# A change to a kernel

A Trainium2 kernel in raw Bass. Each change is traced through the code before it is run; then its result is given, and at the end why.

## The inputs

From the reference program:

~~~python
kernel_name = 'mk_xattn_ffn_d2_seqx_r8_77e9d5'
~~~

The reference program's inputs, by name, type and shape:

~~~text
x: float32 [4, 256, 256]
itok_BxS_13_99985: int32 [4, 256]
ctx_2048: float32 [4, 256, 256]
L0_ffn_weight: bfloat16 [256, 256]
L1_xattn_Wq: float32 [256, 256]
L1_xattn_bq: float32 [256]
L1_xattn_Wkv: float32 [256, 512]
L1_xattn_bkv: float32 [512]
L1_xattn_Wp: float32 [256, 256]
L1_xattn_bp: float32 [256]
L1_ffn_weight: float32 [256, 256]
L1_ffn_bias: float32 [256]
~~~

## The kernel

This version passes the check below. Parts that the changes do not touch are left out, as marked.

~~~python
from contextlib import ExitStack
import concourse.bass as bass
from concourse import mybir
P = 128
F32 = mybir.dt.float32
BF16 = mybir.dt.bfloat16
I16 = mybir.dt.int16
I32 = mybir.dt.int32
F16 = mybir.dt.float16
U8 = mybir.dt.uint8
ALU = mybir.AluOpType
ACT = mybir.ActivationFunctionType
AX = mybir.AxisListType
EPS = 1e-5
ROUND = 1.5 * 2.0 ** 23
E4M3_MAX = 448.0
E4M3_MIN_NORMAL = 2.0 ** -6
E4M3_ROUND = 1.5 * 2.0 ** 20
E4M3_SHIFT = 2.0 ** 20
LN255 = 5.541263545158426
VOCAB = 12500
FIRST_MAINS = 3
QT_BANK = 5
KEY_PARTS = (4, 6)
NORM_AT = 4
PARTS = 3
PAIRS = 4
PT = 4
UNPACK_LAG = 6
WEIGH_LAG = 7
FILLERS = 4
BIAS_AT = 9
HALF_UNIT = 2.0 ** 24
DIVIDE_AT = 9
TURN_AT = 9
COPY_AT = 10
PROJECT_AT = 11
ADD_AT = 15
UNITS = ((0, 1), (2, 3), (4, 5), (6,), (7,))
ROOTS = ((0, 2), (2, 4), (4, 7), (7, 8))
BY_ACT = 2
def build(nc, x, tok, ctx_in, w8, wq, bq, wkv, bkv, wp, bp, wt, bt, scratch, out):
    T = x.shape[0] * x.shape[1]
    D = x.shape[2]
    NT = T // P
    NK = ctx_in.shape[0] * ctx_in.shape[1]
    KT = NK // P
    E = ctx_in.shape[0]
    C = D // P
    H = 16
    HD = D // H
    NP = H // 2
    PER = VOCAB // E
    SCALE = 1.0 / HD ** 0.5
    assert (T, D, NK, E) == (1024, 256, 1024, 4)
    x_v = x.rearrange("b s d -> (b s) d").rearrange("(p t) d -> p t d", t=NT)
# ... lines 57 to 60 left out
    with ExitStack() as st:
        def sb(name, shape, dt=F32):
            return st.enter_context(nc.sbuf_tensor(name, shape, dt))
        def sem(name):
            return st.enter_context(nc.semaphore(name))
        xs = sb("xs", [P, NT, D])
        hs = sb("hs", [P, NT, D])
        tokens = sb("tokens", [P, NT], I32)
# ... lines 69 to 96 left out
        bq_b = sb("bq_b", [P, D])
        bp_b = sb("bp_b", [P, D])
        bt_b = sb("bt_b", [P, D])
        identf = sb("identf", [P, P])
        identb = sb("identb", [P, P], BF16)
        onesf = sb("onesf", [P, P])
# ... lines 103 to 151 left out
        G = 2
        NG = NT // G
# ... lines 154 to 168 left out
        PW = NK + NK // 2
# ... lines 170 to 179 left out
        ps = st.enter_context(nc.psum_tensor("ps", [P, 8, 512], F32))
        TRB = [4, 5]
        KVB = [6, 7, 2, 3]
        NS = 3
        PV_BANKS = [6, 7]
        ld_ctx = [sem("ld_ctx0"), sem("ld_ctx1")]
        ld_x, ld_tok, ld_wkv, ld_bkv = sem("ld_x"), sem("ld_tok"), sem("ld_wkv"), sem("ld_bkv")
        ld_w8, ld_wt, ld_wq, ld_wp, ld_b = sem("ld_w8"), sem("ld_wt"), sem("ld_wq"), sem("ld_wp"), sem("ld_b")
        scattered, ld_sorted, ld_order = sem("scattered"), sem("ld_sorted"), sem("ld_order")
        stored = sem("stored")
# ... lines 190 to 204 left out
        y_full, y_added = sem("y_full"), sem("y_added")
        kround, kd_ready, krest1 = sem("kround"), sem("kd_ready"), sem("krest1")
        khi, kmid, klo = sem("khi"), sem("kmid"), sem("klo")
        keys_zeroed = sem("keys_zeroed")
        keys_turned = [sem(f"keys_turned{r}") for r in range(KT)]
        vmax_ready, vdiag_ready, vn_ready, vals_ready = sem("vmax_ready"), sem("vdiag_ready"), sem("vn_ready"), sem("vals_ready")
        scaled_wp = sem("scaled_wp")
        hmax_ready, hinv_ready, hdiv_ready, fe_ready = sem("hmax_ready"), sem("hinv_ready"), sem("hdiv_ready"), sem("fe_ready")
        sab_ready, zeros_ready, nmr3_ready, qdiv_ready = sem("sab_ready"), sem("zeros_ready"), sem("nmr3_ready"), sem("qdiv_ready")
        h8_ready, h8T_full, h8T_ready = sem("h8_ready"), sem("h8T_full"), sem("h8T_ready")
        o8_full, o8_ready, x2_ready = sem("o8_full"), sem("o8_ready"), sem("x2_ready")
        h3T_full, h3T_ready, q_full, qraw_ready = sem("h3T_full"), sem("h3T_ready"), sem("q_full"), sem("qraw_ready")
        qinv_ready, qint_ready, qcopy_ready = sem("qinv_ready"), sem("qint_ready"), sem("qcopy_ready")
        qT_full, qT_by_act = sem("qT_full"), sem("qT_by_act")
        q_turned = [sem(f"q_turned{t}") for t in range(NT)]
        s_full, max_ready, scaled_max, bias_ready = sem("s_full"), sem("max_ready"), sem("scaled_max"), sem("bias_ready")
        exp_done, unpacked, pv_done = sem("exp_done"), sem("unpacked"), sem("pv_done")
        turned = [sem(f"turned{i}") for i in range(PAIRS)]
        linv_ready, att_ready, x3b_ready = sem("linv_ready"), sem("att_ready"), sem("x3b_ready")
        attT_full, attT_ready, proj_full, x3_ready = sem("attT_full"), sem("attT_ready"), sem("proj_full"), sem("x3_ready")
        unpacked_last = sem("unpacked_last")
        h4T_full, h4T_ready, tern_full, x4_ready = sem("h4T_full"), sem("h4T_ready"), sem("tern_full"), sem("x4_ready")
        def pair_turned(eng, t, w):
            eng.wait_ge(turned[w % PAIRS], t * (16 * (NP // PAIRS)) + 16 * (w // PAIRS + 1))
        def prob_of(w):
            return (prob_low if w % PAIRS < 2 else prob_high)[:, w % 2, :]
        def before(t, u, d=1):
            return (t, u - d) if u >= d else (t - 1, u - d + H)
        def count(t, u):
            return t * H + (u + 1)
        def first_tile(t):
            return t == 0
        def score_buffer(k, u):
            return (k * H + u) % NS
        def score_banks(k, u):
            first = 2 * score_buffer(k, u)
            return ps[:, first:first + 2, :].rearrange("p a n -> p (a n)")
        def tiles(engine, body):
            for t in range(NT):
                body(t, t % NS)
        job_list = [("main", t) for t in range(FIRST_MAINS)] + [("extra", e) for e in range(1, E)]
        job_list += [("main", t) for t in range(FIRST_MAINS, NT)]
        JOBS = len(job_list)
        def sums_step(t):
            return FIRST_MAINS + E + 1 + t // 2 if t <= FIRST_MAINS else t + E + 1
        def tiles_at(step):
            return [t for t in range(NT) if sums_step(t) == step]
        TURN_BANKS = [4, 5, 2, 3, 4]
        PRODUCT_BANKS = [0, 1, 0, 1, 5]
        block = st.enter_context(nc.Block())
        @block.sync
        def _(sp):
            for g in range(2):
                sp.dma_start(ctx[:, 4 * g:4 * g + 4, :], ctx_v[:, 4 * g:4 * g + 4, :]).then_inc(ld_ctx[g], 16)
            sp.dma_start(wkv_s[:, :, :], wkv.rearrange("(c p) n -> p c n", p=P)).then_inc(ld_wkv, 16)
            sp.dma_start(w8_s[:, :, :], w8.rearrange("(c p) n -> p c n", p=P)).then_inc(ld_w8, 16)
            sp.dma_start(wt_s[:, :, :], wt.rearrange("(c p) n -> p c n", p=P)).then_inc(ld_wt, 16)
            sp.dma_start(wq_s[:, :, :], wq.rearrange("(c p) n -> p c n", p=P)).then_inc(ld_wq, 16)
            sp.dma_start(wp_s[:, :, :], wp.rearrange("(c p) n -> p c n", p=P)).then_inc(ld_wp, 16)
            for b_s, b in ((bq_b, bq), (bp_b, bp), (bt_b, bt)):
                sp.dma_start(b_s[:, :], b.partition_broadcast(P)).then_inc(ld_b, 16)
            sp.wait_ge(scattered, 16 * NT)
            sp.dma_start(xs[:, :, :], sorted_v[:, :, 0:D]).then_inc(ld_sorted, 16)
            sp.dma_start(token_of[:, :].unsqueeze(2), sorted_v[:, :, D:D + 1].bitcast(I32),
                         allow_slow_non_contiguous=True).then_inc(ld_order, 16)
            sp.wait_ge(consts, 6)
            sp.wait_ge(klo, 1)
            for r in range(KT):
                for a in range(2):
                    sp.dma_start_transpose(keysT[:, a, :, r * P:(r + 1) * P],
                                           ksplit[:, r * H:(r + 1) * H, :, :].rearrange("p a s d -> p (a s d)")).then_inc(
                                               keys_turned[r], 16)
            sp.wait_ge(zeros_ready, 1)
            for i in range(2):
                for r in range(i * KT // 2, (i + 1) * KT // 2):
                    sp.wait_ge(keys_turned[r], 32)
                for a in range(2):
                    other = slice(P // 2, P) if a == 0 else slice(0, P // 2)
                    sp.dma_start(keysT[other, a, :, i * NK // 2:(i + 1) * NK // 2],
                                 zeros[other, :].unsqueeze(1).broadcast_to([P // 2, NP, NK // 2])).then_inc(keys_zeroed, 16)
            def attention(t, k):
                for w in range(NP):
                    sp.wait_ge(exp_done, count(t, 2 * w + 1))
                    if not (first_tile(t) and w < PAIRS):
                        sp.wait_ge(pv_done, count(*before(t, 2 * w + 1, 2 * PAIRS)))
                    else:
                        for i in range(max(1, w * PW // NK), (w * PW + PW - 1) // NK + 1):
                            sp.wait_ge(q_turned[i], 16)
                    sp.dma_start_transpose(rawT[:, w % PAIRS, :, :], prob_of(w)).then_inc(turned[w % PAIRS], 16)
            sp.wait_ge(vals_ready, 1)
            for t in range(1, NT):
                sp.wait_ge(qint_ready, (1, 3)[t // (NT // 2)])
                sp.wait_ge(qcopy_ready, (2, 3)[t // (NT // 2)])
                sp.dma_start_transpose(qT[:, t, :, :], qint[:, t, :, :].rearrange("p h x -> p (h x)")).then_inc(q_turned[t], 16)
            sp.wait_ge(qT_full, 1)
            tiles(sp, attention)
        @block.gpsimd
        def _(pool):
            n = [0]
            def step(ins):
                n[0] += 1
                ins.then_inc(pool_done, 1)
                pool.wait_ge(pool_done, n[0])
            g = nc.gpsimd
            g.memset(identf[:, :], 0.0).then_inc(consts, 1)
            g.memset(identb[:, :], 0.0).then_inc(consts, 1)
            g.memset(onesf[:, :], 1.0).then_inc(consts, 1)
            g.memset(half[:, :], -0.5).then_inc(consts, 1)
            g.memset(zeros[:, :].bitcast(F32), 0.0).then_inc(zeros_ready, 1)
# ... lines 314 to 330 left out
            def inverse_root(lo, hi, signal=None):
                step(g.tensor_scalar(vareps[:, lo:hi], mv[:, lo:hi, 1], EPS, None, ALU.add))
                root = g.tensor_tensor(rstd[:, lo:hi], vareps[:, lo:hi], half[:, 0:hi - lo], ALU.pow)
                if signal is None:
                    step(root)
                else:
                    root.then_inc(signal, 1)
# ... lines 338 to 365 left out
            for k in range(2):
                part = slice(k * NT // 2, (k + 1) * NT // 2)
                pool.wait_ge(qdiv_ready, k + 1)
                g.tensor_scalar(qscale[:, part, :], qdiv[:, part, :], SCALE, None, ALU.mult).then_inc(qinv_ready, 1)
            def exp_bias(t, u):
                pool.wait_ge(max_ready, count(t, u))
                if not (first_tile(t) and u < 4):
                    pool.wait_ge(exp_done, count(*before(t, u, 4)))
                slot = slice(u % 4, u % 4 + 1)
                g.tensor_scalar(ebias[:, slot], nmax[:, slot], qscale[:, t, u:u + 1], LN255,
                                ALU.mult, ALU.add).then_inc(bias_ready, 1)
            def unpack(t, u):
                w, half_of = u // 2, u % 2
                if half_of == 0:
                    pair_turned(pool, t, w)
                    if not (first_tile(t) and u < 2 * PT):
                        pool.wait_ge(pv_done, count(*before(t, u, 2 * PT)))
                part = slice(half_of * KT // 4, (half_of + 1) * KT // 4)
                g.tensor_copy(byteT[:, w % PT, part, :, :],
                              rawT[:, w % PAIRS, part, :].bitcast(U8).rearrange(
                                  "p b (q j) -> p b j q", j=2)).then_inc(unpacked, 1)
            def attention(t, k):
                for u in range(H):
                    exp_bias(t, u)
                    if not (first_tile(t) and u < UNPACK_LAG):
                        unpack(*before(t, u, UNPACK_LAG))
                    if u in (BIAS_AT, BIAS_AT + 1):
                        part = slice((u - BIAS_AT) * P, (u - BIAS_AT + 1) * P)
                        g.tensor_tensor(xs[:, t, part], xs[:, t, part], bp_b[:, part], ALU.add).then_inc(x3b_ready, 1)
            pool.wait_ge(ld_b, 48)
            pool.wait_ge(h3_ready, NT)
            pool.wait_ge(qinv_ready, 2)
            tiles(pool, attention)
            def fourth_root(i):
                pool.wait_ge(sums4_ready, ROOTS[i][1])
                inverse_root(*ROOTS[i], rstd4)
            def scatter_output(i):
                pool.wait_ge(x4_ready, i + 1)
                for t in UNITS[i]:
                    g.indirect_dma_start(out_rows, bass.IndirectOffsetOnAxis(ap=token_of[:, t:t + 1], axis=0),
                                         x4[:, t, :], None).then_inc(stored, 16)
            fourth_root(0)
            for u in range(H - UNPACK_LAG, H - 2 * BY_ACT):
                unpack(NT - 1, u)
            fourth_root(1)
            fourth_root(2)
            pool.wait_ge(ld_order, 16)
            scatter_output(0)
            scatter_output(1)
            fourth_root(3)
            for i in range(2, len(UNITS)):
                scatter_output(i)
            pool.wait_ge(stored, 16 * NT)
        @block.scalar
        def _(act):
# ... lines 421 to 426 left out
            for g in range(2):
                act.wait_ge(ctxT_full, 2 * g + 2)
                a.copy(ctxT[:, 1, 512 * g:512 * g + 512], ps[:, 2 * g + 1, :]).then_inc(ctxT_by_act, 1)
            def copy_hT(j):
                act.wait_ge(hT_full, j + 1)
                if j >= 2:
                    act.wait_ge(z_full, j - 1)
                a.copy(hT[:, j % 2, 0:C, :], ps[:, TRB[0], 0:D].rearrange("p (c q) -> p c q", c=C)).then_inc(hT_ready, 1)
            def copy_guT(j):
                act.wait_ge(guT_full, j + 1)
                if j >= 2:
                    act.wait_ge(y_full, j - 1)
                a.copy(guT[:, j % 2, :, :], ps[:, TRB[1], 0:D].rearrange("p (c q) -> p c q", c=C)).then_inc(guT_ready, 1)
            def second_norm(t):
                act.wait_ge(rstd2, t + 1)
                a.activation(hs[:, t, :], xs[:, t, :], ACT.Identity, bias=nmr[:, t:t + 1],
                             scale=rstd[:, t:t + 1]).then_inc(h2_ready, 1)
            def key_parts(s):
                k3 = krest[:, :, :, :].rearrange("p r h d -> p (r h) d")
                for i, (need, done) in enumerate(((kd_ready, khi), (krest1, kmid))):
                    if s - KEY_PARTS[i] in (0, 1):
                        rows = slice((s - KEY_PARTS[i]) * KT * H // 2, (s - KEY_PARTS[i] + 1) * KT * H // 2)
                        act.wait_ge(need, 1)
                        a.copy(ksplit[:, rows, i, :], k3[:, rows, :]).then_inc(done, 1)
            copy_hT(0)
            for s in range(JOBS + 3):
# ... lines 453 to 470 left out
            def copy_h8(g):
                act.wait_ge(h8T_full, g + 1)
                if g >= 2:
                    act.wait_ge(o8_full, g - 1)
                a.copy(h8T[:, g % 2, :, :].rearrange("p c q -> p (c q)"),
                       ps[:, 6 + g % 2, :].bitcast(BF16)[:, 0:G * D]).then_inc(h8T_ready, 1)
            def scale_o8(g):
                act.wait_ge(o8_full, g + 1)
                if g >= 2:
                    act.wait_ge(x2_ready, g - 1)
                else:
                    act.wait_ge(sab_ready, 1)
                a.activation(o8[:, g % 2, :], ps[:, g % 2, :], ACT.Copy, scale=sab[:, 0:1]).then_inc(o8_ready, 1)
# ... lines 484 to 488 left out
            def copy_group(g, full, dst, bank, free_after, signal):
                act.wait_ge(full, g + 1)
                if g >= 2:
                    act.wait_ge(free_after, g - 1)
                a.copy(dst[:, g % 2, :, :].rearrange("p c q -> p (c q)"), ps[:, bank, :]).then_inc(signal, 1)
            def third_norm(k):
                act.wait_ge(nmr3_ready, k + 1)
                for t in range(k * NT // 2, (k + 1) * NT // 2):
                    a.activation(hs[:, t, :], xs[:, t, :], ACT.Identity, bias=nmr[:, t:t + 1],
                                 scale=rstd[:, t:t + 1]).then_inc(h3_ready, 1)
            third_norm(0)
# ... lines 500 to 504 left out
            for k in range(2):
                rows = slice(k * NT // 2 * H, (k + 1) * NT // 2 * H)
                act.wait_ge(qint_ready, 1 + k)
                for i in range(1 + k, PARTS):
                    a.copy(ksplit[:, rows, i, :], ksplit[:, rows, 0, :]).then_inc(qcopy_ready, 1)
                if k == 0:
                    act.wait_ge(qT_full, 1)
                    a.copy(qT[:, 0, :, :].rearrange("p j q -> p (j q)"), ps[:, QT_BANK, :].bitcast(BF16)).then_inc(qT_by_act, 1)
            def head_exp(t, k, u):
                w = u // 2
                act.wait_ge(bias_ready, count(t, u))
                if u % 2 == 0 and not (first_tile(t) and w < PAIRS):
                    pair_turned(act, *((t, w - PAIRS) if w >= PAIRS else (t - 1, w - PAIRS + NP)))
                if u % 2 == 0:
                    probs = prob_of(w)[:, 0:NK // 2].bitcast(U8).rearrange("p (b q j) -> p b q j", q=P, j=2)
                    s_in = score_banks(k, u).rearrange("p (b j q) -> p b q j", j=2, q=P)
                else:
                    probs, s_in = prob_of(w)[:, NK // 2:PW], score_banks(k, u)
                a.activation(probs, s_in, ACT.Exp,
                             bias=ebias[:, u % 4:u % 4 + 1], scale=qscale[:, t, u:u + 1],
                             accum_out=lsum[:, t, u:u + 1]).then_inc(exp_done, 1)
            def copy_att(t):
                act.wait_ge(attT_full, t + 1)
                if t >= 2:
                    act.wait_ge(proj_full, t - 1)
                a.copy(attT[:, t % 2, :, :].rearrange("p c q -> p (c q)"),
                       ps[:, PV_BANKS[t % 2], 0:D]).then_inc(attT_ready, 1)
            def attention(t, k):
                for u in range(H):
                    head_exp(t, k, u)
                    if u == COPY_AT and not first_tile(t):
                        copy_att(t - 1)
            tiles(act, attention)
            def copy_h4(i):
                act.wait_ge(h4T_full, i + 1)
                if i >= 2:
                    act.wait_ge(tern_full, i - 1)
                n4 = len(UNITS[i]) * C
                a.copy(hT[:, i % 2, 0:n4, :].rearrange("p c q -> p (c q)"),
                       ps[:, TURN_BANKS[i], 0:n4 * P]).then_inc(h4T_ready, 1)
            def unpack_last(w):
                pair_turned(act, NT - 1, w)
                act.wait_ge(pv_done, count(NT - 1, 2 * w - 2 * PT))
                a.copy(byteT[:, w % PT, :, :, :],
                       rawT[:, w % PAIRS, 0:KT // 2, :].bitcast(U8).rearrange("p b (q j) -> p b j q", j=2)).then_inc(unpacked_last, 1)
            unpack_last(NP - 2)
            copy_h4(0)
            unpack_last(NP - 1)
            copy_h4(1)
            copy_att(NT - 1)
            for i in range(2, len(UNITS)):
                copy_h4(i)
        @block.vector
        def _(dve):
            v = nc.vector
            n = [0]
            def step(ins):
                n[0] += 1
                ins.then_inc(dve_done, 1)
                dve.wait_ge(dve_done, n[0])
            dve.wait_ge(ld_tok, 16)
            for e in range(1, E):
                last = v.tensor_scalar(ge[:, e - 1, :], tokens[:, :], float(PER * e), None, ALU.is_ge)
            step(last)
            v.tensor_scalar(mask[:, 0, :], ge[:, 0, :], -1.0, 1.0, ALU.mult, ALU.add)
            for e in range(1, E - 1):
                v.tensor_tensor(mask[:, e, :], ge[:, e - 1, :], ge[:, e, :], ALU.subtract)
            v.tensor_copy(mask[:, E - 1, :], ge[:, E - 2, :]).then_inc(mask_ready, 1)
            dve.wait_ge(colsum_full, 1)
            v.tensor_copy(colsum[:, :], ps[0:E * NT, 4, 0:P]).then_inc(colsum_ready, 1)
            dve.wait_ge(ranks_full, 1)
            step(v.tensor_tensor(ranks[:, :, :], ps[:, 5, 0:E * NT].rearrange("p (e t) -> p e t", e=E), mask[:, :, :],
                                 ALU.mult))
            step(v.tensor_reduce(dest_f[:, :], ranks[:, :, :].rearrange("p e t -> p t e"), AX.X, ALU.add))
            v.tensor_copy(dest[:, :], dest_f[:, :]).then_inc(dest_ready, 1)
            step(v.tensor_copy(starts[:, :], ps[:, 5, E * NT:E * NT + E]))
            dve.wait_ge(rowid_ready, 4)
            step(v.tensor_scalar(expert[:, :, :], rowid[:, :, :], starts[:, 1:2], None, ALU.is_ge))
            for e in range(2, E):
                step(v.scalar_tensor_tensor(expert[:, :, :], rowid[:, :, :], starts[:, e:e + 1], expert[:, :, :],
                                            ALU.is_ge, ALU.add))
            v.tensor_tensor(is_main[:, :], expert[:, 0, :], expert[:, 1, :], ALU.is_equal)
            v.tensor_copy(tile_expert[:, :], expert[:, 1, :])
# ... lines 588 to 599 left out
            def wide_wait():
                wide_uses[0] += 1
                dve.wait_ge(wide_full, wide_uses[0])
            def wide_free(ins):
                ins.then_inc(wide_used, 1)
                dve.wait_ge(wide_used, wide_uses[0])
            def fp8_round(t, e, q, signal):
                step(v.tensor_scalar(e.bitcast(I32), t.bitcast(I32), 0x7F800000, None, ALU.bitwise_and))
                step(v.tensor_scalar(e, e, E4M3_MIN_NORMAL, E4M3_ROUND, ALU.max, ALU.mult))
                step(v.tensor_tensor(t, t, e, ALU.add))
                v.tensor_tensor(q, t, e, ALU.subtract).then_inc(signal, 1)
            def weights(r):
                if r == 0:
                    dve.wait_ge(ld_w8, 16)
                    v.tensor_reduce(wamax[:, :], w8_s[:, :, :], AX.XY, ALU.max,
                                    apply_absolute_value=True).then_inc(w_ready, 1)
                if r == 1:
                    wide_wait()
# ... lines 618 to 629 left out
            def first_norm_sums():
                dve.wait_ge(ld_sorted, 16)
                for t in range(NT):
                    v.bn_stats(stats[:, t, :], xs[:, t, :]).then_inc(dve_done, 1)
                n[0] += NT
                dve.wait_ge(dve_done, n[0])
                for t in range(NT):
                    last = v.bn_aggr(mv[:, t, :], stats[:, t, :])
                last.then_inc(sums1_ready, 1)
            dve.wait_ge(ld_bkv, 16)
            for r in range(KT):
                dve.wait_ge(kv_full, r + 1)
                v.tensor_tensor(kv[:, r, :], ps[:, KVB[r % 4], :], bkv_b[:, :], ALU.add).then_inc(kv_ready, 1)
                if r == NORM_AT:
                    first_norm_sums()
# ... lines 645 to 651 left out
            def background(s):
# ... lines 653 to 656 left out
                if s in (1, 2):
# ... lines 658 to 660 left out
                    k2 = kq[:, part, :, :].rearrange("p r h d -> p (r h d)")
                    v.tensor_scalar(k2, k2, ROUND, ROUND, ALU.add, ALU.subtract).then_inc(kround, 1)
                if s in (3, 4):
                    c = s - 3
                    v.tensor_reduce(vmax[:, c * P:(c + 1) * P], kv[:, :, D + c * P:D + (c + 1) * P].rearrange("p r c -> p c r"),
                                    AX.X, ALU.max, apply_absolute_value=True).then_inc(vmax_ready, 1)
                if s == 6:
                    wide_wait()
# ... lines 669 to 698 left out
            def largest_h(t):
                dve.wait_ge(h2_ready, t + 1)
                v.tensor_reduce(hmax[:, t:t + 1], hs[:, t, :], AX.X, ALU.max,
                                apply_absolute_value=True).then_inc(hmax_ready, 1)
            def gate(j):
                z = ps[:, j % 2, 0:D]
                dve.wait_ge(sig_ready, j + 1)
                step(v.tensor_tensor(zz[:, j % 2, :], z, sig[:, j % 2, :], ALU.mult))
                if j >= 2:
                    dve.wait_ge(guT_full, j - 1)
                v.tensor_tensor(gu[:, j % 2, :], z, zz[:, j % 2, :], ALU.mult).then_inc(gu_ready, 1)
            def add_expert(j):
                y = ps[:, 2 + j % 2, 0:D]
                dve.wait_ge(y_full, j + 1)
                kind, which = job_list[j]
                if kind == "extra":
                    dve.wait_ge(extra_ready, 2 * which)
                    row, rows_mask = xs[:, first_tiles[which - 1], :], extra_mask[:, which - 1:which]
                else:
                    row, rows_mask = xs[:, which, :], is_main[:, which:which + 1]
                v.scalar_tensor_tensor(row, y, rows_mask, row, ALU.mult, ALU.add).then_inc(y_added, 1)
                dve.wait_ge(y_added, j + 1)
            def second_sums(t):
                step(v.bn_stats(stats[:, t, :], xs[:, t, :]))
                v.bn_aggr(mv[:, t, :], stats[:, t, :]).then_inc(sums2_ready, 1)
# ... lines 724 to 746 left out
            def tokens_of(a, g):
                return a[:, G * g:G * g + G, :].rearrange("p t d -> p (t d)")
            def take_exponent(g):
                dve.wait_ge(fe_ready, g + 1)
                e = fe[:, g, :].bitcast(I32)
                v.tensor_scalar(e, e, 0x7F800000, 0x00400000, ALU.bitwise_and, ALU.bitwise_or).then_inc(dve_done, 1)
                n[0] += 1
            def add_unit(g):
                dve.wait_ge(hdiv_ready, g + 1)
                v.scalar_tensor_tensor(tokens_of(hs, g), fe[:, g, :], E4M3_MIN_NORMAL * E4M3_ROUND, tokens_of(hs, g),
                                       ALU.max, ALU.add).then_inc(dve_done, 1)
                n[0] += 1
            def subtract_unit(g):
                if g >= 2:
                    dve.wait_ge(h8T_full, g - 1)
                v.scalar_tensor_tensor(h8[:, g % 2, :], fe[:, g, :], E4M3_MIN_NORMAL * E4M3_ROUND, tokens_of(hs, g),
                                       ALU.max, ALU.subtract).then_inc(h8_ready, 1)
# ... lines 764 to 774 left out
            def norm_tiles(lo, hi, signal):
                for t in range(lo, hi):
                    v.tensor_scalar(hs[:, t, :], xs[:, t, :], mv[:, t, 0:1], rstd[:, t:t + 1],
                                    ALU.subtract, ALU.mult).then_inc(signal, 1)
            def group_sums(g):
                for t in range(G * g, G * g + G):
                    v.bn_stats(stats[:, t, :], xs[:, t, :]).then_inc(dve_done, 1)
                n[0] += G
                dve.wait_ge(dve_done, n[0])
                for t in range(G * g, G * g + G):
                    last = v.bn_aggr(mv[:, t, :], stats[:, t, :])
                return last
            def negative_means(k):
                part = slice(k * NT // 2, (k + 1) * NT // 2)
                dve.wait_ge(rstd3, k + 1)
                v.scalar_tensor_tensor(nmr[:, part], mv[:, part, 0], -1.0, rstd[:, part],
                                       ALU.mult, ALU.mult).then_inc(nmr3_ready, 1)
            for g in range(NG):
                dve.wait_ge(o8_ready, g + 1)
                v.tensor_tensor(tokens_of(xs, g), tokens_of(xs, g), o8[:, g % 2, :], ALU.add).then_inc(x2_ready, 1)
                dve.wait_ge(x2_ready, g + 1)
                last = group_sums(g)
# ... lines 797 to 801 left out
            dve.wait_ge(vn_ready, 1)
            v.tensor_scalar(vals[:, :, :], vq[:, :, :], ROUND, ROUND, ALU.add, ALU.subtract).then_inc(vals_ready, 1)
            def head_max(t, k, u):
                dve.wait_ge(s_full, count(t, u))
                if not (first_tile(t) and u < 4):
                    dve.wait_ge(bias_ready, count(*before(t, u, 4)))
                v.tensor_reduce(nmax[:, u % 4:u % 4 + 1], score_banks(k, u), AX.X, ALU.max,
                                negate=True).then_inc(max_ready, 1)
            dve.wait_ge(ld_b, 48)
            bq_g = bq_b[:, :].unsqueeze(1).broadcast_to([P, G, D])
            for k in range(2):
                for g in range(k * NG // 2, (k + 1) * NG // 2):
                    dve.wait_ge(q_full, g + 1)
                    v.tensor_tensor(qraw[:, G * g:G * g + G, :, :].rearrange("p t h d -> p t (h d)"),
                                    ps[:, 4 + g, :].rearrange("p (t d) -> p t d", d=D), bq_g,
                                    ALU.add).then_inc(qraw_ready, 1)
                dve.wait_ge(qraw_ready, (k + 1) * NG // 2)
                h2 = NT // 2
                part = slice(k * h2, (k + 1) * h2)
                step(v.tensor_reduce(qmax[:, part, :], qraw[:, part, :, :], AX.X, ALU.max, apply_absolute_value=True))
                v.tensor_scalar(qdiv[:, part, :], qmax[:, part, :], 1.0 / 127.0, 1e-8 / SCALE, ALU.mult, ALU.max).then_inc(qdiv_ready, 1)
                dve.wait_ge(qdiv_ready, k + 1)
                step(v.reciprocal(qinv[:, part, :], qdiv[:, part, :]))
                step(v.tensor_tensor(qraw[:, part, :, :], qraw[:, part, :, :],
                                     qinv[:, part, :].unsqueeze(3).broadcast_to([P, h2, H, HD]), ALU.mult))
                if k == 0:
                    for r in range(KT):
                        dve.wait_ge(keys_turned[r], 32)
                for i in range(1 + k):
                    v.tensor_scalar(ksplit[:, k * h2 * H:(k + 1) * h2 * H, i, :],
                                    qraw[:, part, :, :].rearrange("p t h d -> p (t h) d"), ROUND, ROUND,
                                    ALU.add, ALU.subtract).then_inc(qint_ready, 1)
            def invert_sums(t):
                dve.wait_ge(exp_done, count(t, H - 1))
                v.reciprocal(linv[:, :], lsum[:, t, :]).then_inc(linv_ready, 1)
            def add_projection(t):
                dve.wait_ge(proj_full, t + 1)
                dve.wait_ge(x3b_ready, 2 * t + 2)
                v.tensor_tensor(xs[:, t, :], ps[:, PV_BANKS[t % 2], D:2 * D], xs[:, t, :], ALU.add).then_inc(x3_ready, 1)
            def divide(t, k):
                dve.wait_ge(linv_ready, t + 1)
                dve.wait_ge(pv_done, count(t, H - 1))
                v.tensor_tensor(att[:, t, :].rearrange("p (h d) -> p h d", d=HD),
                                ps[:, PV_BANKS[t % 2], 0:D].rearrange("p (h d) -> p h d", d=HD),
                                linv[:, :].unsqueeze(2).broadcast_to([P, H, HD]), ALU.mult).then_inc(att_ready, 1)
            def attention(t, k):
                for u in range(H):
                    head_max(t, k, u)
                    if u == 1 and not first_tile(t):
                        invert_sums(t - 1)
                    if u == DIVIDE_AT and not first_tile(t):
                        divide(t - 1, k - 1)
                    if u == ADD_AT and not first_tile(t):
                        add_projection(t - 1)
            tiles(dve, attention)
            def unit(a, i):
                return a[:, UNITS[i][0]:UNITS[i][-1] + 1, :].rearrange("p t d -> p (t d)")
            def fourth_sums(lo, hi):
                for t in range(lo, hi):
                    v.bn_stats(stats[:, t, :], xs[:, t, :]).then_inc(dve_done, 1)
                n[0] += hi - lo
                dve.wait_ge(dve_done, n[0])
                for t in range(lo, hi):
                    v.bn_aggr(mv[:, t, :], stats[:, t, :]).then_inc(sums4_ready, 1)
            def fourth_norm(i):
                dve.wait_ge(rstd4, [k for k, (lo, hi) in enumerate(ROOTS) if lo <= UNITS[i][0] < hi][0] + 1)
                norm_tiles(UNITS[i][0], UNITS[i][-1] + 1, h4_ready)
            def output_base(i):
                step(v.tensor_tensor(x4[:, UNITS[i][0]:UNITS[i][-1] + 1, :], xs[:, UNITS[i][0]:UNITS[i][-1] + 1, :],
                                     bt_b[:, :].unsqueeze(1).broadcast_to([P, len(UNITS[i]), D]), ALU.add))
            def add_ternary(i):
                dve.wait_ge(tern_full, i + 1)
                v.tensor_tensor(unit(x4, i), ps[:, PRODUCT_BANKS[i], 0:len(UNITS[i]) * D], unit(x4, i), ALU.add).then_inc(x4_ready, 1)
            last_tile = NT - 1
            dve.wait_ge(x3_ready, NT - 1)
            fourth_sums(0, 2)
            fourth_sums(2, 4)
            fourth_norm(0)
            fourth_sums(4, 7)
            invert_sums(last_tile)
            fourth_norm(1)
            output_base(0)
            output_base(1)
            add_ternary(0)
            fourth_norm(2)
            divide(last_tile, last_tile)
            add_ternary(1)
            output_base(2)
            fourth_norm(3)
            add_projection(last_tile)
            dve.wait_ge(x3_ready, NT)
            fourth_sums(last_tile, NT)
            output_base(3)
            add_ternary(2)
            fourth_norm(4)
            output_base(4)
            for i in range(3, len(UNITS)):
                add_ternary(i)
        @block.tensor
        def _(pe):
            m = nc.tensor
            pe.wait_ge(idents, 3)
            def keep_warm(n, bank):
                for i in range(n):
                    m.transpose(ps[:, bank, :].bitcast(BF16)[:, i % 8 * P:(i % 8 + 1) * P], identb[:, :], identb[:, :])
            pe.wait_ge(mask_ready, 1)
            masks = mask[:, :, :].rearrange("p e t -> p (e t)")
            pairs = E * NT
            m.matmul(ps[0:pairs, 4, 0:P], masks, onesf[:, :], start=True, stop=True).then_inc(colsum_full, 1)
            m.matmul(ps[:, 5, 0:pairs], tri[:, :], masks, start=True, stop=False)
            pe.wait_ge(colsum_ready, 1)
            m.matmul(ps[:, 5, 0:pairs], colsum[:, :], tri[0:pairs, 0:pairs], start=False, stop=True)
            m.matmul(ps[:, 5, pairs:pairs + E], colsum[:, :], tri[0:pairs, 0:pairs:NT], start=True,
                     stop=True).then_inc(ranks_full, 1)
            for g in range(2):
                pe.wait_ge(ld_ctx[g], 16)
                for c in range(C):
                    for r in range(4):
                        last = m.transpose(ps[:, 2 * g + c, r * P:(r + 1) * P], ctx[:, 4 * g + r, c * P:(c + 1) * P],
                                           identf[:, :])
                    last.then_inc(ctxT_full, 1)
            def weights(r):
                wide = ps[:, 5, :]
                if r == 1:
                    pe.wait_ge(w_ready, 1)
                    pe.wait_ge(sched_ready, 1)
                    m.transpose(wide[0:1, 0:P], wamax[:, 0:1], identf[:, :]).then_inc(wide_full, 1)
                if r == 2:
                    pe.wait_ge(w_ready, 2)
                    pe.wait_ge(wide_used, 1)
                    m.matmul(wide[:, 0:1], onesf[0:1, :], w1[:, 1:2], start=True, stop=True).then_inc(wide_full, 1)
                if r == KT - 1:
                    pe.wait_ge(w_ready, 3)
# ... lines 935 to 964 left out
            def expert_product(j, bank, lhs, full):
                kind, which = job_list[j]
                e = which if kind == "extra" else tile_experts[which]
                for c in range(C):
                    last = m.matmul(ps[:, bank, 0:D], lhs[:, c, :], ctxT_e[:, c, e, :], start=(c == 0), stop=(c == C - 1))
                last.then_inc(full, 1)
# ... lines 971 to 990 left out
            def expert_gu(j):
                pe.wait_ge(gu_ready, j + 1)
                if j >= 1:
                    pe.wait_ge(guT_ready, j)
                else:
                    pe.wait_ge(wide_used, 3)
                for c in range(C):
                    last = m.transpose(ps[:, TRB[1], c * P:(c + 1) * P], gu[:, j % 2, c * P:(c + 1) * P], identf[:, :])
                last.then_inc(guT_full, 1)
# ... lines 1000 to 1026 left out
            pe.wait_ge(wide_used, 6)
            m.transpose(ps[0:1, 7, 0:P], hmax1[:, 0:1], identf[:, :]).then_inc(wide_full, 1)
            pe.wait_ge(hmax_ready, NT + 2)
            pe.wait_ge(wide_used, 7)
            m.matmul(ps[:, 7, 0:2], onesf[0:1, :], h1[:, 1:3], start=True, stop=True).then_inc(wide_full, 1)
            pe.wait_ge(sab_ready, 1)
            for g in range(3):
# ... lines 1034 to 1036 left out
            def h8_turn(g):
                pe.wait_ge(h8_ready, g + 1)
                if g >= 2:
                    pe.wait_ge(h8T_ready, g - 1)
                h8t = ps[:, 6 + g % 2, :].bitcast(BF16)
                for c in range(G * C):
                    last = m.transpose(h8t[:, c * P:(c + 1) * P], h8[:, g % 2, c * P:(c + 1) * P], identb[:, :])
                last.then_inc(h8T_full, 1)
            def h8_product(g):
                pe.wait_ge(h8T_ready, g + 1)
                if g >= 2:
                    pe.wait_ge(o8_ready, g - 1)
                for i in range(G):
                    for c in range(C):
                        last = m.matmul(ps[:, g % 2, i * D:(i + 1) * D], h8T[:, g % 2, i * C + c, :], w8T[:, c, :],
                                        start=(c == 0), stop=(c == C - 1))
                last.then_inc(o8_full, 1)
# ... lines 1054 to 1063 left out
            def turn_group(g, src, bank, need, full):
                pe.wait_ge(need, G * g + G)
                for t in range(G * g, G * g + G):
                    for c in range(C):
                        k = (t % G) * C + c
                        last = m.transpose(ps[:, bank, k * P:(k + 1) * P], src[:, t, c * P:(c + 1) * P], identf[:, :])
                last.then_inc(full, 1)
            def product_group(g, lhs, w, bank, need, full):
                pe.wait_ge(need, g + 1)
                for i in range(G):
                    for c in range(C):
                        last = m.matmul(ps[:, bank, i * D:(i + 1) * D], lhs[:, g % 2, i * C + c, :], w[:, c, :],
                                        start=(c == 0), stop=(c == C - 1))
                last.then_inc(full, 1)
# ... lines 1078 to 1082 left out
            def scores(t, k, u):
                if not (first_tile(t) and u < NS):
                    pe.wait_ge(exp_done, count(*before(t, u, NS)))
                if u == 0 and not first_tile(t):
                    pe.wait_ge(q_turned[t], 16)
                bank = 2 * score_buffer(k, u)
                for b in range(2):
                    last = m.matmul(ps[:, bank + b, :], qT[:, t, u // 2, :], keysT[:, u % 2, u // 2, 512 * b:512 * b + 512],
                                    start=True, stop=True)
                last.then_inc(s_full, 1)
            keep_warm(8, 3)
# ... lines 1094 to 1100 left out
            keep_warm(8, 3)
            def weigh(t, k, u, fillers=True):
                if t == NT - 1 and u % 2 == 0 and u >= H - 2 * BY_ACT:
                    pe.wait_ge(unpacked_last, u // 2 - NP + BY_ACT + 1)
                elif u % 2 == 0:
                    pe.wait_ge(unpacked, t * H + u + 2)
                else:
                    pair_turned(pe, t, u // 2)
                if u == 0 and t >= 2:
                    pe.wait_ge(x3_ready, t - 1)
                if fillers:
                    idle = ps[:, PV_BANKS[t % 2], D:2 * D].bitcast(BF16)
                    for i in range(FILLERS):
                        m.transpose(idle[:, i * P:(i + 1) * P], identb[:, :], identb[:, :])
                out = ps[:, PV_BANKS[t % 2], u * HD:(u + 1) * HD]
                for r in range(KT):
                    if u % 2 == 0:
                        probT = byteT[:, (u // 2) % PT, r // 2, r % 2, :]
                    else:
                        probT = rawT[:, (u // 2) % PAIRS, KT // 2 + r, :]
                    last = m.matmul(out, probT.bitcast(F16), vals[:, r, u * HD:(u + 1) * HD],
                                    start=(r == 0), stop=(r == KT - 1))
                last.then_inc(pv_done, 1)
            def att_turn(t):
                pe.wait_ge(att_ready, t + 1)
                for c in range(C):
                    last = m.transpose(ps[:, PV_BANKS[t % 2], c * P:(c + 1) * P], att[:, t, c * P:(c + 1) * P], identf[:, :])
                last.then_inc(attT_full, 1)
            def project(t, c):
                if c == 0:
                    pe.wait_ge(attT_ready, t + 1)
                    pe.wait_ge(scaled_wp, 1)
                last = m.matmul(ps[:, PV_BANKS[t % 2], D:2 * D], attT[:, t % 2, c, :], wp_s[:, c, :],
                                start=(c == 0), stop=(c == C - 1))
                if c == C - 1:
                    last.then_inc(proj_full, 1)
            def attention(t, k):
                final = t == NT - 1
                for u in range(H):
                    if u + NS < H:
                        scores(t, k, u + NS)
                    elif not final:
                        scores(t + 1, k + 1, u + NS - H)
                    if u in (TURN_AT, PROJECT_AT, PROJECT_AT + 1) and not first_tile(t):
                        if u == TURN_AT:
                            att_turn(t - 1)
                        else:
                            project(t - 1, u - PROJECT_AT)
                        weigh(t, k, u - WEIGH_LAG, fillers=False)
                    elif u >= WEIGH_LAG:
                        weigh(t, k, u - WEIGH_LAG)
                    elif not first_tile(t):
                        weigh(t - 1, k - 1, u - WEIGH_LAG + H)
            def h4_turn(i):
                pe.wait_ge(h4_ready, UNITS[i][-1] + 1)
                if i == 4:
                    pe.wait_ge(h4T_ready, 1)
                k4 = 0
                for t in UNITS[i]:
                    for c in range(C):
                        last = m.transpose(ps[:, TURN_BANKS[i], k4 * P:(k4 + 1) * P], hs[:, t, c * P:(c + 1) * P], identf[:, :])
                        k4 += 1
                last.then_inc(h4T_full, 1)
            def ternary(i):
                pe.wait_ge(h4T_ready, i + 1)
                if i in (2, 3):
                    pe.wait_ge(x4_ready, i - 1)
                for k4 in range(len(UNITS[i])):
                    for c in range(C):
                        last = m.matmul(ps[:, PRODUCT_BANKS[i], k4 * D:(k4 + 1) * D], hT[:, i % 2, k4 * C + c, :], wtT[:, c, :],
                                        start=(c == 0), stop=(c == C - 1))
                last.then_inc(tern_full, 1)
            pe.wait_ge(vals_ready, 1)
            pe.wait_ge(keys_zeroed, 4 * 16)
            pe.wait_ge(qT_by_act, 1)
            for u in range(NS):
                scores(0, 0, u)
            pe.wait_ge(qraw_ready, NG)
            tiles(pe, attention)
            def late_weigh(u):
                weigh(NT - 1, NT - 1, u)
            late_weigh(9)
            pe.wait_ge(exp_done, NT * H)
            keep_warm(8, TURN_BANKS[3])
            h4_turn(0)
            late_weigh(10)
            late_weigh(11)
            ternary(0)
            late_weigh(12)
            late_weigh(13)
            h4_turn(1)
            ternary(1)
            late_weigh(14)
            late_weigh(15)
            att_turn(NT - 1)
            h4_turn(2)
            project(NT - 1, 0)
            project(NT - 1, 1)
            ternary(2)
            h4_turn(3)
            ternary(3)
            keep_warm(8, TURN_BANKS[3])
            h4_turn(4)
            ternary(4)
_NAMES = ["x", "itok_BxS_13_99985", "ctx_2048", "L0_ffn_weight", "L1_xattn_Wq", "L1_xattn_bq", "L1_xattn_Wkv",
          "L1_xattn_bkv", "L1_xattn_Wp", "L1_xattn_bp", "L1_ffn_weight", "L1_ffn_bias"]
def kernel(**inputs):
    import numpy as np
    import concourse.bacc as bacc
    from concourse.bass_utils import run_bass_kernel_spmd
    nc = bacc.Bacc("TRN2", target_bir_lowering=False, num_devices=1)
    arrays, args = {}, []
    for name in _NAMES:
        a = np.ascontiguousarray(inputs[name])
        arrays[f"in_{name}"] = a
        args.append(nc.dram_tensor(f"in_{name}", a.shape, mybir.dt.from_np(a.dtype), kind="ExternalInput").ap())
    shape = inputs["x"].shape
    out = nc.dram_tensor("out_0", shape, mybir.dt.float32, kind="ExternalOutput").ap()
    scratch = nc.dram_tensor("scratch", (shape[0] * shape[1], shape[2] + 1), mybir.dt.float32, kind="Internal").ap()
# ... lines 1220 to 1223 left out
~~~

## The check

Each version is built for the chip and then run in the instruction-level simulator with its race detector on. The run must end, and the outputs must be finite and agree with the reference within bounds. A version can fail by a data race, a semaphore race, a deadlock, NaN or inf, wrong values, a read of memory that it has not written, or a refusal by the build. The simulator fills memory that was never written with NaN and refuses most reads of bytes that still belong to an earlier tile.

## Change 1, to the kernel above

~~~diff
--- before.py
+++ after.py
@@ -29,13 +29,13 @@
 UNPACK_LAG = 6
 WEIGH_LAG = 7
 FILLERS = 4
-BIAS_AT = 9
 HALF_UNIT = 2.0 ** 24
 DIVIDE_AT = 9
 TURN_AT = 9
 COPY_AT = 10
 PROJECT_AT = 11
-ADD_AT = 15
+RESIDUAL_AT = 10
+MOVE_AT = 14
 UNITS = ((0, 1), (2, 3), (4, 5), (6,), (7,))
 ROOTS = ((0, 2), (2, 4), (4, 7), (7, 8))
 BY_ACT = 2
@@ -220,7 +220,7 @@
         s_full, max_ready, scaled_max, bias_ready = sem("s_full"), sem("max_ready"), sem("scaled_max"), sem("bias_ready")
         exp_done, unpacked, pv_done = sem("exp_done"), sem("unpacked"), sem("pv_done")
         turned = [sem(f"turned{i}") for i in range(PAIRS)]
-        linv_ready, att_ready, x3b_ready = sem("linv_ready"), sem("att_ready"), sem("x3b_ready")
+        linv_ready, att_ready = sem("linv_ready"), sem("att_ready")
         attT_full, attT_ready, proj_full, x3_ready = sem("attT_full"), sem("attT_ready"), sem("proj_full"), sem("x3_ready")
         unpacked_last = sem("unpacked_last")
         h4T_full, h4T_ready, tern_full, x4_ready = sem("h4T_full"), sem("h4T_ready"), sem("tern_full"), sem("x4_ready")
@@ -389,9 +389,6 @@
                     exp_bias(t, u)
                     if not (first_tile(t) and u < UNPACK_LAG):
                         unpack(*before(t, u, UNPACK_LAG))
-                    if u in (BIAS_AT, BIAS_AT + 1):
-                        part = slice((u - BIAS_AT) * P, (u - BIAS_AT + 1) * P)
-                        g.tensor_tensor(xs[:, t, part], xs[:, t, part], bp_b[:, part], ALU.add).then_inc(x3b_ready, 1)
             pool.wait_ge(ld_b, 48)
             pool.wait_ge(h3_ready, NT)
             pool.wait_ge(qinv_ready, 2)
@@ -529,11 +526,16 @@
                     act.wait_ge(proj_full, t - 1)
                 a.copy(attT[:, t % 2, :, :].rearrange("p c q -> p (c q)"),
                        ps[:, PV_BANKS[t % 2], 0:D]).then_inc(attT_ready, 1)
+            def move_sum(t):
+                act.wait_ge(proj_full, t + 1)
+                a.copy(xs[:, t, :], ps[:, PV_BANKS[t % 2], D:2 * D]).then_inc(x3_ready, 1)
             def attention(t, k):
                 for u in range(H):
                     head_exp(t, k, u)
                     if u == COPY_AT and not first_tile(t):
                         copy_att(t - 1)
+                    if u == MOVE_AT and not first_tile(t):
+                        move_sum(t - 1)
             tiles(act, attention)
             def copy_h4(i):
                 act.wait_ge(h4T_full, i + 1)
@@ -552,7 +554,9 @@
             unpack_last(NP - 1)
             copy_h4(1)
             copy_att(NT - 1)
-            for i in range(2, len(UNITS)):
+            copy_h4(2)
+            move_sum(NT - 1)
+            for i in range(3, len(UNITS)):
                 copy_h4(i)
         @block.vector
         def _(dve):
@@ -834,10 +838,6 @@
             def invert_sums(t):
                 dve.wait_ge(exp_done, count(t, H - 1))
                 v.reciprocal(linv[:, :], lsum[:, t, :]).then_inc(linv_ready, 1)
-            def add_projection(t):
-                dve.wait_ge(proj_full, t + 1)
-                dve.wait_ge(x3b_ready, 2 * t + 2)
-                v.tensor_tensor(xs[:, t, :], ps[:, PV_BANKS[t % 2], D:2 * D], xs[:, t, :], ALU.add).then_inc(x3_ready, 1)
             def divide(t, k):
                 dve.wait_ge(linv_ready, t + 1)
                 dve.wait_ge(pv_done, count(t, H - 1))
@@ -851,8 +851,6 @@
                         invert_sums(t - 1)
                     if u == DIVIDE_AT and not first_tile(t):
                         divide(t - 1, k - 1)
-                    if u == ADD_AT and not first_tile(t):
-                        add_projection(t - 1)
             tiles(dve, attention)
             def unit(a, i):
                 return a[:, UNITS[i][0]:UNITS[i][-1] + 1, :].rearrange("p t d -> p (t d)")
@@ -888,7 +886,6 @@
             add_ternary(1)
             output_base(2)
             fourth_norm(3)
-            add_projection(last_tile)
             dve.wait_ge(x3_ready, NT)
             fourth_sums(last_tile, NT)
             output_base(3)
@@ -1126,12 +1123,16 @@
                 for c in range(C):
                     last = m.transpose(ps[:, PV_BANKS[t % 2], c * P:(c + 1) * P], att[:, t, c * P:(c + 1) * P], identf[:, :])
                 last.then_inc(attT_full, 1)
+            def residual(t):
+                total = ps[:, PV_BANKS[t % 2], D:2 * D]
+                m.matmul(total, identf[:, :], xs[:, t, :], start=True, stop=False)
+                m.matmul(total, onesf[0:1, :], bp_b[0:1, :], start=False, stop=False)
             def project(t, c):
                 if c == 0:
                     pe.wait_ge(attT_ready, t + 1)
                     pe.wait_ge(scaled_wp, 1)
                 last = m.matmul(ps[:, PV_BANKS[t % 2], D:2 * D], attT[:, t % 2, c, :], wp_s[:, c, :],
-                                start=(c == 0), stop=(c == C - 1))
+                                start=False, stop=(c == C - 1))
                 if c == C - 1:
                     last.then_inc(proj_full, 1)
             def attention(t, k):
@@ -1141,9 +1142,11 @@
                         scores(t, k, u + NS)
                     elif not final:
                         scores(t + 1, k + 1, u + NS - H)
-                    if u in (TURN_AT, PROJECT_AT, PROJECT_AT + 1) and not first_tile(t):
+                    if u in (TURN_AT, RESIDUAL_AT, PROJECT_AT, PROJECT_AT + 1) and not first_tile(t):
                         if u == TURN_AT:
                             att_turn(t - 1)
+                        elif u == RESIDUAL_AT:
+                            residual(t - 1)
                         else:
                             project(t - 1, u - PROJECT_AT)
                         weigh(t, k, u - WEIGH_LAG, fillers=False)
@@ -1171,6 +1174,7 @@
                                         start=(c == 0), stop=(c == C - 1))
                 last.then_inc(tern_full, 1)
             pe.wait_ge(vals_ready, 1)
+            pe.wait_ge(ld_b, 48)
             pe.wait_ge(keys_zeroed, 4 * 16)
             pe.wait_ge(qT_by_act, 1)
             for u in range(NS):
@@ -1194,6 +1198,7 @@
             late_weigh(15)
             att_turn(NT - 1)
             h4_turn(2)
+            residual(NT - 1)
             project(NT - 1, 0)
             project(NT - 1, 1)
             ternary(2)
~~~

### Trace

1. The diff, hunk by hunk.
- Constants: BIAS_AT and ADD_AT go; RESIDUAL_AT = 10 and MOVE_AT = 14 come.
- Semaphores: x3b_ready goes.
- Pool attention: the `bp_b` addition into `xs[:, t]` goes.
- Scalar: `move_sum(t)` waits proj_full, copies PV bank columns D:2D to `xs[:, t]` and increments x3_ready. It runs at u = 14, and after `copy_h4(2)` in the tail.
- Vector: `add_projection` and its calls go.
- Tensor: `residual(t)` puts two matmuls in columns D:2D of the PV bank; `project` uses start=False. `residual(t - 1)` runs at u = 10 and in the tail between `h4_turn(2)` and `project`. A wait `ld_b, 48` is added.

2. Does any reader of a removed name remain? The x3b_ready increments and the wait `2 * t + 2` both go, as do both users of ADD_AT and BIAS_AT. Pool's `ld_b` wait stays and is harmless. This closes.

3. Is the arithmetic the same? Formerly xs + bp + att·wp. Now the identity matmul yields `xs[:, t, :]`, onesf row 0 times bp_b row 0 adds the bias to all 128 partitions, and two `project` matmuls add att·wp. `onesf` is memset to 1.0, and `bp_b` is a partition broadcast, so row 0 is the bias. Shapes are K=128, M=128, N=256, then K=1, M=128, N=256: 1 KiB in one 2 KiB bank. The values agree.

4. Do the written-bits support the group? The first residual matmul has start=True, which per the Trainium skill's PSUM page clears bits across the whole bank but not data, then sets those of columns 256..511. Columns 0..255 hold finished transposes, whose data survives. Between residual at u=10 and project at u=11 and 12, PE issues scores (banks 0 to 5) and weigh(t, 3) or weigh(t, 4) into the other PV bank. For t=1, residual(0) uses bank 6 and weigh(1, 3) bank 7. Project with start=False therefore accumulates correctly.

5. Are the new operands ready? PE waits `ld_b, 48`, all three bias loads, before attention. For `xs[:, t]`, DVE wrote it in the x2 addition. `third_norm` reads it after nmr3_ready, which follows that addition and its wait, and Pool's path through h3_ready and bias_ready reaches PE through exp_done. Pool no longer writes it. `move_sum` overwrites it only after proj_full, incremented behind residual and project on PE, whose matmuls complete in order. The write cannot overtake the read.

6. Can the new scalar wait at u=14 lock the queues? Take t=1. `move_sum(0)` needs proj_full 1, from PE at u=12. PE there issues scores(1, 15), needing exp_done for unit 12, already issued by ACT. The earlier weigh(1, 4) at u=11 needs unpacked 1*16+6 = 22, meaning Pool's unpack of unit 5, done in Pool's u=11 trip. Pool needs max_ready of unit 11, whose scores PE issued at u=8. ACT has issued exponentials through unit 14. No cycle arises. A middle tile, t=4, has the same distances.

7. Does bank reuse remain guarded? weigh(2, 0) waits x3_ready 1, supplied by `move_sum(0)` in tile 1 after the bank read. weigh(7, 0) waits x3_ready 6, supplied in tile 6. ACT alone increments x3_ready, so its counts are ordered. DVE reads the sums after x3_ready 7, and tile 7 after x3_ready 8.

8. Can the tail lock? ACT does `copy_att(7)`, `copy_h4(2)`, `move_sum(7)`. PE does `att_turn(7)`, `h4_turn(2)`, `residual(7)`, `project(7)`, `ternary(2)`. h4_turn(2) needs h4_ready 6, and DVE issues fourth_norm(2) before divide(7). `copy_h4(2)` needs tern_full 1, already issued. DVE then waits x3_ready 8 after fourth_norm(3). Nothing circular appears.

9. Does residual touch a bank that another engine uses? Trace t=1. At u=9 PE runs `att_turn(0)`: transposes into bank 6, columns 0:256, with `last.then_inc(attT_full, 1)`. ACT after head_exp(1, 10) runs `copy_att(0)`: `act.wait_ge(attT_full, t + 1)` is 1, then it reads `ps[:, PV_BANKS[t % 2], 0:D]`, bank 6, all partitions, incrementing attT_ready. At u=10 PE runs `residual(0)`, writing bank 6, columns 256:512, on all partitions. Residual has no wait. PE's wait on that copy's own increment is `pe.wait_ge(attT_ready, t + 1)`, and it sits in project at u=11, after residual.

10. Could another PE wait close it? Before residual at u=10 PE issues scores(1, 13), which waits exp_done count(1, 10) = 27. That is the increment of head_exp(1, 10), the ACT instruction immediately before `copy_att(0)`. It shows head_exp finished, not that the copy finished. Indeed it releases PE just when ACT reaches the copy. PE must first run two score matmuls, but nothing makes PE await the copy. weigh(1, 2) at u=9 waits only on unpacking, and weigh(1, 3) follows residual. attT_full is already met by then, so ACT's read and PE's write are unordered.

11. Do disjoint columns excuse it? The PSUM page of the Trainium skill says that a TensorE write and a ScalarE read in the same bank and quadrant collide even at disjoint columns, and that guards belong by bank. Here all four quadrants are shared. The old code obeyed this, since its first D:2D write after att_turn was project, behind attT_ready.

12. Do later tiles and the tail repeat it? t=4: bank 7, residual(3) waits for exp_done 75 through scores(4, 13), while copy_att(3) follows that exponential. Tail: after att_turn(7), h4_turn(2) waits only on h4_ready 6, and residual(7) writes bank 7, while copy_att(7) reads bank 7. Again no attT_ready wait lies between.

13. Weighing: arithmetic, accumulation bits, xs ordering and progress all hold. The fault found is the unordered PE write and ACT read of one PV bank, first met at t=1, u=10, and repeated per tile. The forecast is a data race reported as a PSUM bank conflict; the remaining doubt is whether the detector flags disjoint columns of one bank.

Verdict before the run: it fails with a data race (chance of passing: 10 in 100).

### Result

The version failed with a data race.

~~~text
PsumBankConflict: PSUM bank conflict (core 0): PE WRITE(ps) and the earlier Activation READ(ps) both use PSUM bank 6, partitions 0-31, and nothing orders them: the earlier instruction is Activation instruction #112 and engine PE is only synchronized with Activation instructions through #111.
Prior Instruction I-1429 : ACT TensorCopy wait:S[attT_full]>=1 out=[dt.float32@attT_set:[[512, 128], [1, 256]]] in=[dt.float32@ps_set+3072:[[4096, 128], [1, 256]]]  update:S[attT_ready]++1
Current Instruction I-3690 :  PE Matmult out=[dt.float32@ps_set+3328:[[4096, 128], [1, 256]]] in=[dt.float32@xs_set:[[2048, 128], [1, 256]], dt.float32@identf_set:[[128, 128], [1, 128]]] start_tensor_calc=True stop_tensor_calc=False tile_size=(128, 128) tile_position=(0, 0) 
~~~

## Trying a fix

Steps 9 to 12 found this fault. The ACT TensorCopy #112, waiting `attT_full` >= 1, is `copy_att(0)` reading bank 6; I-3690 is the identity matmul of `residual(0)`. PE is synchronized only through ACT #111. A repair can put a wait on `attT_ready` before `residual`'s first write, tail included.

~~~diff
--- before.py
+++ after.py
@@ -1125,4 +1125,5 @@
                 last.then_inc(attT_full, 1)
             def residual(t):
+                pe.wait_ge(attT_ready, t + 1)
                 total = ps[:, PV_BANKS[t % 2], D:2 * D]
                 m.matmul(total, identf[:, :], xs[:, t, :], start=True, stop=False)
~~~

The wait orders every residual write behind `copy_att(t)`, in the loop and in the tail. It should not lock: at u = 10 `att_turn` and the scores through unit 13 are already issued, and `copy_att` needs only those. In the tail `h4_turn(0)`, `h4_turn(1)` and `att_turn(7)` come first. The remaining risk is a hidden fault in the ordering of `xs` for PE, or in left-out lines; the counts of `attT_ready` stay unchanged. Chance of passing: 88 in 100.

The patched version passed the check.

The run confirms that the wait in `residual` orders its writes in loop and tail and adds no deadlock; the patched version was not run on a chip. It cures the fault and gives up the overlap with the copy of `residual` and, in the loop, of the `weigh` that PE issues between `residual` and the wait in `project`; that wait becomes redundant. The forecast's "`copy_att` needs only those" is false: for t >= 2 it also waits `proj_full`, and `head_exp` before it waits `bias_ready`.

## Why change 1 failed

The rule is to guard PSUM by bank and quadrant, not by address, as the Trainium skill's PSUM page states. Before the change, the first D:2D write after `att_turn` was the one in `project`, behind `attT_ready`.

A chip would be harmed if the accesses overlap: the page measured that pairing, disjoint columns included, raising `PSUM_COLLISION`, and colliding reads mostly get wrong data.

The trace in hindsight. Steps 9 and 10 decided it, and both hold. Recounted: count(1, 10) = 27, count(4, 10) = 75, unpacked 16+4+2 = 22, x3_ready 1 and 6, h4_ready 6, tern_full 1. The result settles step 13's doubt: the checker flags disjoint columns of one bank. Step 12's later tiles and tail were not reached by the failing run; the patched version has the wait there too. No deciding step rested on left-out lines.

To carry over. When a change puts a new matmul before an existing wait, check every other engine that may still read or write that PSUM bank in the same quadrants, disjoint columns included, and find which exact instruction of that engine the last wait covers.
